# A change to a kernel

A Trainium2 kernel in raw Bass. Each change is traced through the code before it is run; then its result is given, and at the end why.

## The inputs

From the reference program:

~~~python
kernel_name = 'mk_vit_tower_cls_d1_tok_img1024_r4_862ef4'
~~~

The reference program's inputs, by name, type and shape:

~~~text
x: float32 [16, 3, 128, 128]
cls_tok: float32 [1, 1, 256]
L0_tok_W: float32 [256, 768]
L0_tok_b: float32 [256]
L0_attn_qkv_w: float32 [256, 768]
L0_attn_qkv_b: float32 [768]
L0_attn_out_w: float32 [256, 256]
L0_attn_out_b: float32 [256]
L0_attn_g_attn: float32 [256]
L0_attn_b_attn: float32 [256]
L0_attn_g1: float32 [256]
L0_attn_b1: float32 [256]
L0_attn_g2: float32 [256]
L0_attn_b2: float32 [256]
L0_attn_w_ctx: float32 [256, 256]
L0_attn_w_x: float32 [256, 256]
L0_attn_b_inl: float32 [256]
L0_attn_ff_w1: float32 [256, 1024]
L0_attn_ff_b1: float32 [1024]
L0_attn_ff_w2: float32 [1024, 256]
L0_attn_ff_b2: float32 [256]
L0_ffn_gate_w: float32 [8, 256]
L0_ffn_gate_b: float32 [8]
L0_ffn_w1: float32 [8, 256, 1024]
L0_ffn_b1: float32 [8, 1024]
L0_ffn_w2: float32 [8, 1024, 256]
L0_ffn_b2: float32 [8, 256]
~~~

## The kernel

This version passes the check below. Parts that the changes do not touch are left out, as marked.

~~~python
from contextlib import ExitStack
# ... lines 2 to 7 stand in the diff
ACT = mybir.ActivationFunctionType
AX_X = mybir.AxisListType.X
P = 128
IMG = 16
PATCHES = 64
SEQ = PATCHES + 1
TOK = IMG * SEQ
D = 256
KD = D // P
KPATCH = 768 // P
NCH = 4
CI = IMG // NCH
CT = CI * SEQ
CP = CI * PATCHES
H = 16
HD = D // H
HG = H // KD
HB = 4
FF = 1024
KF = FF // P
# ... lines 28 to 30 left out
E = 8
EH = 1024
KE = EH // P
WE = KD * EH + KE * D
NT = -(-TOK // P)
LAST = TOK - (NT - 1) * P
TP = NT * P
SLOT_TILES = (2 * TOK + E * (P - 1)) // P
CAP = NT * P
ALL_TILES = (E - 1) * NT + SLOT_TILES - (TOK // P)
ROUTED = ((0, 2 * CT // P), (2 * CT // P, NT))
XR = 4
NEG = -3.0e38
VEC = (("tok_b", KD), ("cls", KD), ("g_attn", KD), ("b_attn", KD), ("g1", KD), ("b1", KD), ("g2", KD), ("b2", KD),
       ("b_inl", KD), ("qk_b", 2 * KD), ("out_b", KD), ("ff_b1", KF), ("ff_b2", KD), ("moe_b1", E * KE))
# ... lines 46 to 62 left out
def vit_block(nc, patches, tok_w, qkv_w, out_w, ctx_w, x_w, ff1_w, ff2_w, moe_w, gate_w, vec, v_b, gate_b, moe_b2,
              out):
    slots = nc.dram_tensor("slots", (ALL_TILES * P, 2), F32, kind="Internal").ap()
    tokens = nc.dram_tensor("tokens", (TOK + P, D), F32, kind="Internal").ap()
    acc = nc.dram_tensor("acc", (TOK + P, D), F32, kind="Internal").ap()
    with ExitStack() as ctx:
        def sb(name, shape, dt=F32):
            return ctx.enter_context(nc.sbuf_tensor(name, shape, dt))
        def sem(name):
            return ctx.enter_context(nc.semaphore(name))
        def carve(flat, at, *dims):
            n = 1
            for d in dims:
                n *= d
            names = "abcd"[:len(dims)]
            view = flat[:, at:at + n].rearrange(f"p ({' '.join(names)}) -> p {' '.join(names)}",
                                                **dict(zip(names, dims)))
            return view, at + n
        W = sb("W", [P, E * WE])
        at = (E - 1) * WE
        wtok, at = carve(W, at, KPATCH, D)
        wqkv, at = carve(W, at, KD, 3 * D)
        wout, at = carve(W, at, KD, D)
        wctx, at = carve(W, at, KD, D)
        at = (E - 2) * WE
        wff1, at = carve(W, at, KD, FF)
        wff2, at = carve(W, at, KF, D)
        qk, _ = carve(W, (E - 3) * WE, 2, 2 * KD, 2 * SEQ)
        wx = sb("wx", [P, KD, D])
        wxd = sb("wxd", [P, KD, D])
        gate_t = sb("gate_t", [P, KD, E])
        vecs = sb("vecs", [P, NVEC])
        vec_at, at = {}, 0
        for name, n in VEC:
            vec_at[name] = at
            at += n
        def vcol(name, m=0, n=1):
            return vecs[:, vec_at[name] + m:vec_at[name] + m + n]
# ... lines 101 to 109 stand in the diff
        rT, _ = carve(arena, 3 * KD * TOK, KD, TOK)
        xc = sb("xc", [P, 2, KD, CT])
        sq = sb("sq", [P, 2, KD, CT])
        rs = sb("rs", [P, 2, CT])
        pe, u = xc, sq
        pt = [carve(arena, (2 + i) * KD * TOK, KPATCH, CP)[0] for i in range(2)]
        kx = [carve(arena, (2 * KD + i) * TOK, KD, HG, SEQ)[0] for i in range(2)]
        ex, pT = [], []
        at = 3 * KD * TOK
        for i in range(2):
            view, at = carve(arena, at, HG, SEQ)
            ex.append(view)
        for i in range(2):
            view, at = carve(arena, at, 2, HB * SEQ)
            pT.append(view)
        fh = [carve(arena, (2 + i) * KD * TOK, KF, CT)[0] for i in range(2)]
        at = KD * TOK
        sh, va = [], []
        for i in range(2):
            view, at = carve(arena, at, HG, SEQ)
            sh.append(view)
        for i in range(2):
            view, at = carve(arena, at, H, HD + 1)
            va.append(view)
        att, at = carve(arena, at, H, HD)
        assert at <= 2 * KD * TOK
        xi = sb("xi", [P, 2, KD, 2 * SEQ])
        ffb_buf = xi[:, :, :, :].rearrange("p a b s -> p (a b s)").rearrange("p (k t) -> p k t", k=KD)
        mx = sb("mx", [P, 2, HG])
        rc = sb("rc", [P, H])
        rows = [carve(arena, KD * TOK + t * D, D)[0] for t in range(NT - 1)]
# ... lines 141 to 151 stand in the diff
        ident = sb("ident", [P, P])
        identb = sb("identb", [P, P], BF16)
        maskb = sb("maskb", [P, HB, SEQ], BF16)
        mean_m = sb("mean_m", [P, P])
        ones = sb("ones", [P, P])
        below = sb("below", [P, P])
        head_of = sb("head_of", [P, HG])
        eps = sb("eps", [P, 1])
        before = sb("before", [P, E, E])
        iw = sb("iw", [P, 2 * NT + SLOT_TILES + 2 * E], I32)
        fw = sb("fw", [P, 2 * NT + SLOT_TILES + 2 * E])
        multiples, at = carve(fw, 0, NT)
        token_no, at = carve(fw, at, NT)
        tile_no, at = carve(fw, at, SLOT_TILES)
        rank, at = carve(fw, at, E)
        region, at = carve(fw, at, E)
        valid = sb("valid", [P, NT])
        zero = sb("zero", [P, D])
        empty = sb("empty", [ALL_TILES, P, 2])
        pairs = sb("pairs", [P, 2, NT, 2])
        info = sb("info", [P, SLOT_TILES, 2])
# ... lines 173 to 182 left out
        past_k = sb("past_k", [P, SLOT_TILES, E - 1])
# ... lines 184 to 187 left out
        te_k = sb("te_k", [P, SLOT_TILES, E - 1])
        te = sb("te", [P, SLOT_TILES])
        tile_expert = sb("tile_expert", [P, SLOT_TILES], I32)
        tb = sb("tb", [P, SLOT_TILES])
        tile_base = sb("tile_base", [P, SLOT_TILES], I32)
        gates = sb("gates", [P, NT, E])
        b1t = sb("b1t", [P, 2, KE])
        PS = ctx.enter_context(nc.psum_tensor("PS", [P, 8, 512], F32))
        S = {n: sem(n) for n in (
            "l_tok", "l_pt0", "l_pt1", "l_pt2", "l_pt3", "l_vec", "l_qkv", "l_mid", "l_ff1", "l_ff2", "l_rows",
            "l_moe", "l_moe_late", "slots_empty", "acc_dummies",
            "c_pool", "c_int", "c_dve", "c_pe", "wxd",
            "tok", "h", "cls", "v2a", "v2", "rstd2_ln", "rstd2", "x0", "xna", "xnb", "xn",
            "xi", "qk", "qkev", "kx0", "kx1", "v", "vev", "scores", "mx", "sh", "ex", "T", "pT", "PV", "rc", "att",
            "aT", "attn",
            "o", "ctx", "x1", "z", "u", "e", "xs", "p9", "r",
# ... lines 204 to 210 stand in the diff
        n1 = Norm(sem, "n1", x0T, S["x1"], 1, (6,), (7,))
        n2 = Norm(sem, "n2", x0T, S["x2"], 1, (0, 1), (2, 3))
        n3 = Norm(sem, "n3", hT, S["hp"], 1, (0,), (1,))
        def chunk(c):
            return slice(c * CT, (c + 1) * CT)
        def over_k(ap, n):
            return ap.unsqueeze(1).broadcast_to([P, KD, n])
        def attention_steps(eng, step):
            step(0, 0, 0)
            with eng.Fori(0, IMG // CI - 1) as c:
                for j in range(CI):
                    step(c * CI + (1 + j), (1 + j) % CI, c * (CI // 2) + (2 + j) // 2)
# ... lines 223 to 234 stand in the diff
        def _(sp):
            sp.dma_start(wtok, tok_w).then_inc(S["l_tok"], 16)
            for c in range(2):
                sp.dma_start(pt[c % 2], patches[c]).then_inc(S[f"l_pt{c}"], 16)
            sp.dma_start(vecs[:, :], vec).then_inc(S["l_vec"], 16)
            sp.dma_start(wqkv, qkv_w).then_inc(S["l_qkv"], 16)
            sp.dma_start(vb_rows[:, :], v_b.broadcast_to([P, D])).then_inc(S["l_rows"], 16)
            sp.dma_start(gb_rows[:, :], gate_b.broadcast_to([P, E])).then_inc(S["l_rows"], 16)
            sp.dma_start(b2_rows[:, :], moe_b2).then_inc(S["l_rows"], 16)
            sp.dma_start(gate_t[:, :, :], gate_w).then_inc(S["l_rows"], 16)
            for c in range(2, NCH):
                sp.wait_ge(S["tok"], c - 1)
                sp.dma_start(pt[c % 2], patches[c]).then_inc(S[f"l_pt{c}"], 16)
            sp.dma_start(wout, out_w).then_inc(S["l_mid"], 16)
# ... lines 249 to 252 left out
            for e in range(E - 3):
                sp.dma_start(W[:, e * WE:(e + 1) * WE], moe_w[e]).then_inc(S["l_moe"], 16)
            sp.wait_ge(S["scores"], 2 * IMG)
            sp.dma_start(W[:, (E - 3) * WE:(E - 2) * WE], moe_w[E - 3]).then_inc(S["l_moe"], 16)
            sp.wait_ge(S["z"], NCH)
            sp.dma_start(W[:, (E - 1) * WE:E * WE], moe_w[E - 1]).then_inc(S["l_moe_late"], 16)
# ... lines 259 to 261 left out
            for t in range(*ROUTED[0]):
                token_rows(t, "tokens_a")
            sp.wait_ge(S["f2"], KD * NCH)
            sp.dma_start(W[:, (E - 2) * WE:(E - 1) * WE], moe_w[E - 2]).then_inc(S["l_moe_late"], 16)
            for t in range(*ROUTED[1]):
                token_rows(t, "tokens_b")
            sp.wait_ge(S["tile_expert"], 1)
            sp.wait_ge(S["scattered"], 16 * 2 * NT)
            for i in range(SLOT_TILES):
                base = sp.value_load(tile_base[0:1, i:i + 1], min_val=0, max_val=(ALL_TILES - 1) * P)
                if i >= XR:
                    sp.wait_ge(S[f"info{i % XR}"], 16 * (i // XR))
                sp.dma_start(info[:, i, :], slots[bass.ds(base, P), :]).then_inc(S[f"info{i % XR}"], 16)
            sp.wait_ge(S["acc_add"], 16 * SLOT_TILES)
            sp.dma_start(out, acc[0:TOK, :]).then_inc(S["out_done"], 16)
            sp.wait_ge(S["out_done"], 16)
        @block.gpsimd
        def _(pool):
# ... lines 280 to 290 left out
            link(pool.memset(ident[:, :], 0.0))
            pool.affine_select(out=ident[:, :], in_=ident[:, :], compare_op=ALU.not_equal, fill=1.0, base=0,
# ... lines 293 to 303 left out
            link(pool.iota(empty[:, :, 1].bitcast(I32), pattern=[[1, P]], base=TOK, channel_multiplier=0))
            pool.dma_start(slots.rearrange("(t p) c -> t (p c)", p=P),
                           empty[:, :, :].rearrange("t p c -> t (p c)")).then_inc(S["slots_empty"], 16)
            pool.dma_start(acc[TOK:TOK + P, :], zero[:, :]).then_inc(S["acc_dummies"], 16)
            pool.dma_start(tokens[CAP:TOK + P, :], zero[0:TOK + P - CAP, :]).then_inc(S["acc_dummies"], 16)
            pool.iota(iw[:, 0:NT], pattern=[[P, NT]], base=0, channel_multiplier=0)
            pool.iota(iw[:, NT:2 * NT], pattern=[[P, NT]], base=0, channel_multiplier=1)
            pool.iota(iw[:, 2 * NT:2 * NT + SLOT_TILES], pattern=[[1, SLOT_TILES]], base=0, channel_multiplier=0)
            pool.iota(iw[:, 2 * NT + SLOT_TILES:2 * NT + SLOT_TILES + E], pattern=[[-1, E]], base=E,
                      channel_multiplier=0)
            pool.iota(iw[:, 2 * NT + SLOT_TILES + E:], pattern=[[CAP, E]], base=0,
                      channel_multiplier=0).then_inc(S["c_int"], 1)
            def pair_in(p, pp):
                pool.wait_ge(S["xn"], 2 * p + 2)
                if not isinstance(p, int) or p >= 2:
                    pool.wait_ge(S["v"], 2 * p - 2)
                pool.tensor_copy(xi[:, pp, :, :], nT[:, :, bass.ds(p * (2 * SEQ), 2 * SEQ)]).then_inc(S["xi"], 2)
            def keys_out(n, pos, p):
                pool.wait_ge(S["qkev"], 2 * p + 2)
                if not isinstance(n, int) or n >= 2:
# ... lines 324 to 333 left out
            def step(i, pos, p):
                if pos % 2 == 1 and (not isinstance(i, int) or i + 3 < IMG):
                    pair_in(p + 1, (pos + 3) // 2 % 2)
                if not isinstance(i, int) or i + 1 < IMG:
                    keys_out(i + 1, (pos + 1) % CI, p)
            attention_steps(pool, step)
            def r_of(n, c):
                pool.wait_ge(S["p9"], n)
                pool.wait_ge(S["xs"], n)
                pool.tensor_tensor(rT[:, :, chunk(c)], pe[:, c % 2, :, :], xsT[:, :, chunk(c)],
                                   ALU.subtract).then_inc(S["r"], 1)
# ... lines 345 to 351 left out
            for batch, (first, behind) in enumerate(ROUTED):
                pool.wait_ge(S["pairs"], batch + 1)
                pool.wait_ge(S["slot_no"], batch + 1)
                for t in range(first, behind):
                    n = P if t < NT - 1 else LAST
                    for k in range(2):
                        pool.indirect_dma_start(
                            out=slots, out_offset=bass.IndirectOffsetOnAxis(ap=slot_i[0:n, k, t:t + 1], axis=0),
                            in_=pairs[0:n, k, t, :], in_offset=None,
                        ).then_inc(S["scattered"], 16)
            def gather(i):
                pool.wait_ge(S[f"info{i % XR}"], 16 * (i // XR + 1))
                if i >= XR:
                    pool.wait_ge(S["xt"], i - XR + 1)
                pool.indirect_dma_start(
                    out=xin[:, i % XR, :], out_offset=None, in_=tokens,
                    in_offset=bass.IndirectOffsetOnAxis(ap=info[:, i, 1:2].bitcast(I32), axis=0),
                ).then_inc(S[f"xin{i % XR}"], 16)
            def add_rows(i):
                pool.wait_ge(S["yev"], i + 1)
                if i > 0:
                    pool.wait_ge(S["acc_add"], 16 * i)
                pool.indirect_dma_start(
                    out=acc, out_offset=bass.IndirectOffsetOnAxis(ap=info[:, i, 1:2].bitcast(I32), axis=0),
                    in_=yt[:, i % 2, :], in_offset=None, compute_op=ALU.add,
                ).then_inc(S["acc_add"], 16)
            pool.wait_ge(S["acc_dummies"], 16 * 2)
            pool.wait_ge(S["tokens_a"], 16 * (ROUTED[0][1] - ROUTED[0][0]))
            pool.wait_ge(S["tokens_b"], 16 * (ROUTED[1][1] - ROUTED[1][0]))
            pool.wait_ge(S["fh"], KF * NCH)
            pool.wait_ge(S["f2"], KD * NCH)
            for i in range(XR - 1):
# ... lines 384 to 386 left out
            for i in range(SLOT_TILES):
                if i + XR - 1 < SLOT_TILES:
                    gather(i + XR - 1)
                add_rows(i)
        @block.tensor
        def _(pe_):
            mm = pe_.matmul
            def norm_mean(n, c):
# ... lines 395 to 398 left out
                for k in range(KD):
                    last = mm(PS[:, bank, 0:CT], mean_m[:, :], n.source[:, k, chunk(c)], start=k == 0,
                              stop=k == KD - 1)
                last.then_inc(n.mean, 1)
            def norm_var(n, c):
# ... lines 404 to 407 left out
                for k in range(KD):
                    last = mm(PS[:, bank, 0:CT], mean_m[:, :], sq[:, c % 2, k, :], start=k == 0, stop=k == KD - 1)
# ... lines 410 to 412 left out
            def embed(c):
# ... lines 414 to 416 left out
                for m in range(KD):
                    for k in range(KPATCH):
                        last = mm(PS[:, 2 * (c % 2) + m, 0:CP], wtok[:, k, m * P:(m + 1) * P], pt[c % 2][:, k, :],
# ... lines 420 to 430 left out
            def half_in(n, pos):
                pe_.wait_ge(S["xi"], n + 1)
                if not isinstance(n, int) or n >= 1:
                    pe_.wait_ge(S["qkev"], n)
                for i in range(KD):
                    m = pos % 2 * KD + i
                    for k in range(KD):
                        last = mm(PS[:, QK_BANK, i * 2 * SEQ:(i + 1) * 2 * SEQ], wqkv[:, k, m * P:(m + 1) * P],
                                  xi[:, pos // 2, k, :], start=k == 0, stop=k == KD - 1)
                last.then_inc(S["qk"], 1)
            def values(n, pos):
                if not isinstance(n, int) or n >= 2:
                    pe_.wait_ge(S["att"], n - 1)
                for k in range(KD):
                    last = mm(PS[0:SEQ, V_BANK, 0:D], xi[:, pos // 2, k, pos % 2 * SEQ:(pos % 2 + 1) * SEQ],
                              wqkv[:, k, 2 * D:3 * D], start=k == 0, stop=k == KD - 1)
                last.then_inc(S["v"], 1)
            def scores(n, pos, g):
                pe_.wait_ge(S["kx0"] if g == 0 else S["kx1"], n + 1)
                if not isinstance(n, int) or n >= 1:
                    pe_.wait_ge(S["sh"], 2 * n + g - 1)
                for b in range(2):
                    bank = PS[0:SEQ, 2 * g + b, 0:HB * SEQ]
                    mm(bank, identb[0:SEQ, 0:SEQ], maskb[0:SEQ, :, :].rearrange("p h s -> p (h s)"), start=True,
                       stop=False)
                    last = mm(bank, qk[:, pos // 2, g, pos % 2 * SEQ:(pos % 2 + 1) * SEQ],
# ... lines 457 to 459 left out
            def transposes(n, g):
                pe_.wait_ge(S["ex"], 2 * n + g + 1)
                if g == 1 or not isinstance(n, int) or n >= 1:
                    pe_.wait_ge(S["pT"], 2 * n + g)
                if g == 1 and (not isinstance(n, int) or n >= 1):
                    pe_.wait_ge(S["attn"], n)
                for h in range(HG):
                    last = pe_.transpose(PS[0:SEQ, T_BANK + h // HB, (h % HB) * SEQ:(h % HB + 1) * SEQ],
                                         ex[g][0:SEQ, h, :], ident[0:SEQ, 0:SEQ])
                last.then_inc(S["T"], 1)
            def weighted(n, par, g, last_image):
                pe_.wait_ge(S["pT"], 2 * n + g + 1)
                pe_.wait_ge(S["vev"], n + 1 if last_image else n + 2)
                for h in range(HG):
                    a = (g * HG + h) * (HD + 1)
                    last = mm(PS[0:SEQ, V_BANK, a:a + HD + 1],
                              pT[g][0:SEQ, h // HB, (h % HB) * SEQ:(h % HB + 1) * SEQ],
                              va[par][0:SEQ, g * HG + h, :], start=True, stop=True)
                last.then_inc(S["PV"], 1)
            def output_transposed(n):
                pe_.wait_ge(S["att"], n + 1)
                pe_.wait_ge(S["pT"], 2 * n + 2)
                for m in range(KD):
                    a = HB * SEQ + m * SEQ
                    last = pe_.transpose(PS[:, T_BANK + 1, a:a + SEQ],
                                         att[0:SEQ, m * HG:(m + 1) * HG, :].rearrange("p h d -> p (h d)"),
                                         ident[0:SEQ, 0:SEQ])
# ... lines 487 to 496 left out
            def step(i, pos, p):
                more = not isinstance(i, int) or i + 1 < IMG
                after = (pos + 1) % CI
                if not isinstance(i, int) or i + 3 < IMG:
                    half_in(i + 3, (pos + 3) % CI)
                transposes(i, 0)
                if more:
                    if isinstance(i, int) and i == 0:
                        pe_.wait_ge(S["vev"], 1)
                    values(i + 1, after)
                if not isinstance(i, int) or i > 0:
                    output_transposed(i - 1)
                for g in range(KD):
                    if g > 0:
                        transposes(i, g)
                    if more:
                        scores(i + 1, after, g)
                    weighted(i, pos % 2, g, not more)
            attention_steps(pe_, step)
            output_transposed(IMG - 1)
            def project(c):
                pe_.wait_ge(S["attn"], CI * (c + 1))
                if c >= 1:
                    pe_.wait_ge(S["ctx"], c)
                for m in range(KD):
                    for k in range(KD):
                        last = mm(PS[:, 4 + m, 0:CT], wout[:, k, m * P:(m + 1) * P], nT[:, k, chunk(c)],
                                  start=k == 0, stop=k == KD - 1)
                last.then_inc(S["o"], 1)
            def drive(c, w, rhs, begin):
                for m in range(KD):
                    for k in range(KD):
                        last = mm(PS[:, 2 * c + m, 0:CT], w[:, k, m * P:(m + 1) * P], rhs[:, k, chunk(c)],
                                  start=begin and k == 0, stop=not begin and k == KD - 1, skip_group_check=True)
                return last
            def context(c):
                pe_.wait_ge(S["ctx"], c + 1)
                drive(c, wctx, nT, True).then_inc(S["z"], 1)
# ... lines 535 to 550 left out
            pe_.wait_ge(S["ctx"], NCH)
# ... lines 552 to 564 left out
            def ff_in(c, m):
# ... lines 566 to 570 left out
                for k in range(KD):
                    last = mm(PS[:, 4 + i % 2, 0:CT], wff1[:, k, m * P:(m + 1) * P], xsT[:, k, chunk(c)],
                              start=k == 0, stop=k == KD - 1)
                last.then_inc(S["f1"], 1)
            def ff_out(c, m):
# ... lines 576 to 579 left out
                for k in range(KF):
                    last = mm(PS[:, 6 + m, 0:CT], wff2[:, k, m * P:(m + 1) * P], fh[c % 2][:, k, :], start=k == 0,
# ... lines 582 to 607 left out
            def route_tile(t):
                pe_.wait_ge(n3.done, min((t * P + P - 1) // CT + 1, NCH))
                for k in range(KD):
                    last = mm(PS[:, 2, t * E:(t + 1) * E], nT[:, k, t * P:(t + 1) * P], gate_t[:, k, :],
                              start=k == 0, stop=k == KD - 1)
                last.then_inc(S["logit"], 1)
            def row_tile(t):
                if t >= 2:
                    pe_.wait_ge(S["rowev"], t - 1)
                for k in range(KD):
                    last = pe_.transpose(PS[:, 3 + t % 2 * 2, k * P:(k + 1) * P], nT[:, k, t * P:(t + 1) * P],
                                         ident[:, :])
                last.then_inc(S["rowT"], 1)
            def ranks_and_counts(batch):
                pe_.wait_ge(S["member"], batch + 1)
                first, behind = ROUTED[batch]
                mem = member[:, first:behind, :].rearrange("p t e -> p (t e)")
                mm(PS[:, 2, (NT + first) * E:(NT + behind) * E], below[:, :], mem, start=True, stop=True)
                mm(PS[:, 2, (2 * NT + first) * E:(2 * NT + behind) * E], ones[:, :], mem, start=True, stop=True
                   ).then_inc(S["cum"], 1)
            pe_.wait_ge(S["l_rows"], 16 * 4)
            for t in range(*ROUTED[0]):
# ... lines 630 to 632 left out
            for t in range(*ROUTED[0]):
# ... lines 634 to 640 left out
            def gates_transposed(batch):
                pe_.wait_ge(S["gates"], batch + 1)
                for t in range(*ROUTED[batch]):
                    n = P if t < NT - 1 else LAST
                    last = pe_.transpose(PS[0:E, 4 + t // 8, (t % 4) * P:(t % 4) * P + n],
                                         gates[0:n, t, :], ident[0:n, 0:n])
                last.then_inc(S["gTt"], 1)
            def residual_row(t):
# ... lines 649 to 652 left out
                for k in range(KD):
                    to = PS[0:n, bank, k * P:(k + 1) * P]
                    mm(to, gT[0:E, t * P:t * P + n], b2_rows[:, k * P:(k + 1) * P], start=True, stop=False)
                    last = mm(to, hT[:, k, t * P:t * P + n], ident[:, :], start=False, stop=True)
                last.then_inc(S["hrow"], 1)
# ... lines 658 to 665 left out
            for t in range(*ROUTED[1]):
                route_tile(t)
            for t in range(*ROUTED[1]):
                row_tile(t)
            ranks_and_counts(1)
            pe_.wait_ge(S["rowev"], NT)
            gates_transposed(1)
            pe_.wait_ge(S["gTev"], 2)
            for t in range(4, NT):
                residual_row(t)
            def input_tile(i, ring, lap):
                pe_.wait_ge(S[f"xin{ring}"], 16 * (lap + 1))
                if not isinstance(i, int) or i >= 1:
                    pe_.wait_ge(S["xtev"], i)
                for k in range(KD):
                    last = pe_.transpose(PS[:, 5, k * P:(k + 1) * P], xin[:, ring, k * P:(k + 1) * P], ident[:, :])
                last.then_inc(S["xt"], 1)
# ... lines 683 to 705 stand in the diff
                if not isinstance(i, int) or i >= 1:
                    pe_.wait_ge(S["yev"], i)
                for m in range(KE):
                    last = mm(PS[:, 4, 0:D], hid[:, m, :], W[:, bass.ds(w + (KD * EH + m * D), D)],
                              start=m == 0, stop=m == KE - 1)
                last.then_inc(S["l2"], 1)
            pe_.wait_ge(S["l_moe"], 16 * (E - 2))
            pe_.wait_ge(S["l_moe_late"], 16 * 2)
            pe_.wait_ge(S["tile_expert"], 1)
            input_tile(0, 0, 0)
# ... lines 716 to 722 stand in the diff
                    input_tile(i + 2, (ring + 2) % XR, lap + (ring + 2) // XR)
                layer2(i)
            expert_steps(pe_, expert_step)
        @block.scalar
        def _(act):
            f = act.activation
            def norm_square(n, c):
                act.wait_ge(n.centered, c + 1)
                f(sq[:, c % 2, :, :], xc[:, c % 2, :, :], ACT.Square).then_inc(n.squared, 1)
            def norm_rstd(n, c):
                act.wait_ge(n.var, c + 1)
                if c >= 2:
                    act.wait_ge(n.done, c - 1)
                f(rs[:, c % 2, :], PS[:, n.var_banks[c % len(n.var_banks)], 0:CT], ACT.Ln,
# ... lines 737 to 742 left out
            for s in range(NCH + 2):
                if s < NCH:
                    act.wait_ge(S["tok"], s + 1)
                    for m in range(KD):
                        to = hT[:, m, chunk(s)].rearrange("p (i t) -> p i t", i=CI)[:, :, 1:SEQ]
                        last = f(to, PS[:, 2 * (s % 2) + m, 0:CP].rearrange("p (i t) -> p i t", i=CI), ACT.Identity,
# ... lines 749 to 752 left out
                if 0 <= s - 2 < NCH:
# ... lines 754 to 756 left out
                    f(sq[:, c % 2, 0, :], sq[:, c % 2, 0, :], ACT.Ln, bias=eps[:, 0:1]).then_inc(S["rstd2_ln"], 1)
                    act.wait_ge(S["rstd2_ln"], c + 1)
                    f(sq[:, c % 2, 0, :], sq[:, c % 2, 0, :], ACT.Exp, scale=-0.5).then_inc(S["rstd2"], 1)
            def probabilities(n, g):
                act.wait_ge(S["sh"], 2 * n + g + 1)
                if not isinstance(n, int) or n >= 1:
                    act.wait_ge(S["T"], 2 * n + g - 1)
                f(ex[g][0:SEQ, :, :], sh[g][0:SEQ, :, :], ACT.Exp, scale=float(HD) ** -0.5).then_inc(S["ex"], 1)
            def copy_transposed(n, g):
                act.wait_ge(S["T"], 2 * n + g + 1)
                if g == 0 and (not isinstance(n, int) or n >= 1):
                    act.wait_ge(S["aT"], n)
                if not isinstance(n, int) or n >= 1:
                    act.wait_ge(S["PV"], 2 * n + g - 1)
                f(pT[g][0:SEQ, :, :], PS[0:SEQ, 4:6, 0:HB * SEQ], ACT.Copy).then_inc(S["pT"], 1)
            def copy_output(n):
                act.wait_ge(S["aT"], n + 1)
                f(nT[:, :, bass.ds(n * SEQ, SEQ)],
                  PS[:, 5, HB * SEQ:(HB + KD) * SEQ].rearrange("p (k s) -> p k s", k=KD), ACT.Copy
# ... lines 776 to 778 left out
            def step(i, pos, p):
                copy_transposed(i, 0)
                if not isinstance(i, int) or i > 0:
                    copy_output(i - 1)
                copy_transposed(i, 1)
                if not isinstance(i, int) or i + 1 < IMG:
                    for g in range(KD):
                        probabilities(i + 1, g)
            attention_steps(act, step)
            copy_output(IMG - 1)
            def project_out(c):
                act.wait_ge(S["o"], c + 1)
                for m in range(KD):
                    last = f(nT[:, m, chunk(c)], PS[:, 4 + m, 0:CT], ACT.Identity, bias=vcol("out_b", m))
                last.then_inc(S["ctx"], 1)
# ... lines 794 to 814 left out
            def decay(n, c, first):
# ... lines 816 to 818 left out
                f(pe[:, c % 2, :, :], eT[:, :, chunk(c)], ACT.Copy, scale=1.0 - DT).then_inc(S["p9"], 1)
# ... lines 820 to 863 left out
            def row_out(t):
                act.wait_ge(S["rowT"], t + 1)
                f(rows[t], PS[:, 3 + t % 2 * 2, 0:D], ACT.Copy).then_inc(S["rowev"], 1)
            def exponentials(batch):
                act.wait_ge(S["shifted"], batch + 1)
                part = pr[:, ROUTED[batch][0]:ROUTED[batch][1], :]
                f(part, part, ACT.Exp).then_inc(S["exp"], 1)
            def gates_out(batch):
                act.wait_ge(S["gTt"], batch + 1)
                act.wait_ge(S["f2"], KD * NCH)
                for a, b, bank in (((0, 4 * P, 4),), ((4 * P, 8 * P, 4), (8 * P, TOK, 5)))[batch]:
                    last = f(gT[0:E, a:b], PS[0:E, bank, 0:b - a], ACT.Copy)
                last.then_inc(S["gTev"], 1)
            def residual_row_out(t):
                n = P if t < NT - 1 else LAST
                act.wait_ge(S["hrow"], t + 1)
# ... lines 880 to 883 left out
                f(hrow[0:n, t % 2, :], PS[0:n, 6 + t % 2, 0:D], ACT.Copy).then_inc(S["hrowev"], 1)
                act.wait_ge(S["hrowev"], t + 1)
                act.dma_start(acc[t * P:t * P + n, :], hrow[0:n, t % 2, :]).then_inc(S[f"acc_set{t % 2}"], 16)
            exponentials(0)
            ff_bias(2)
            for t in range(*ROUTED[0]):
                row_out(t)
            ff_bias(3, (0,))
            norm_square(n3, 2)
            ff_bias(3, (1,))
            norm_rstd(n3, 2)
            gates_out(0)
            norm_square(n3, 3)
            residual_row_out(0)
            norm_rstd(n3, 3)
            for t in range(1, 4):
                residual_row_out(t)
            exponentials(1)
            for t in range(*ROUTED[1]):
                row_out(t)
# ... lines 904 to 923 stand in the diff
            dve.memset(mean_m[:, :], 1.0 / D)
            dve.memset(ones[:, :], 1.0)
            dve.memset(eps[:, :], EPS).then_inc(S["c_dve"], 1)
            dve.wait_ge(S["l_vec"], 16)
            for m in range(KD):
                to = hT[:, m, :].rearrange("p (i t) -> p i t", i=IMG)[:, :, 0]
                last = dve.tensor_copy(to, vcol("cls", m).broadcast_to([P, IMG]))
            last.then_inc(S["cls"], 1)
            def norm_center(n, c):
                dve.wait_ge(n.mean, c + 1)
                tt(xc[:, c % 2, :, :], n.source[:, :, chunk(c)],
                   over_k(PS[:, n.mean_banks[c % len(n.mean_banks)], 0:CT], CT), ALU.subtract
                   ).then_inc(n.centered, 1)
            def norm_out(n, c, dst, affine=None):
                dve.wait_ge(n.rstd, c + 1)
                ins = tt(dst[:, :, chunk(c)], xc[:, c % 2, :, :], over_k(rs[:, c % 2, :], CT), ALU.mult)
# ... lines 940 to 948 left out
            for s in range(1, NCH + 2):
                if s - 1 < NCH:
                    norm_center(n0, s - 1)
                if s == 1:
                    dve.wait_ge(S["c_int"], 1)
                    dve.tensor_copy(fw[:, :], iw[:, :])
                    dve.tensor_copy(identb[:, :], ident[:, :]).then_inc(S["c_dve"], 1)
# ... lines 956 to 959 left out
                    ts(valid[:, :], token_no, float(TOK), None, ALU.is_lt).then_inc(S["c_dve"], 1)
                if s >= 2:
# ... lines 962 to 964 left out
                    tt(sq[:, c % 2, 0, :], r, r, ALU.mult).then_inc(S["v2a"], 1)
                    dve.wait_ge(S["v2a"], c + 1)
                    tt(sq[:, c % 2, 0, :], sq[:, c % 2, 0, :], var, ALU.mult).then_inc(S["v2"], 1)
                    tt(x0T[:, :, chunk(c)], xc[:, c % 2, :, :], over_k(r, CT), ALU.mult).then_inc(n0.done, 1)
                    dve.wait_ge(n0.done, c + 1)
                    dve.wait_ge(S["rstd2"], c + 1)
                    tt(nT[:, :, chunk(c)], x0T[:, :, chunk(c)], over_k(sq[:, c % 2, 0, :], CT), ALU.mult
                       ).then_inc(S["xna"], 1)
                    dve.wait_ge(S["xna"], c + 1)
                    for m in range(KD):
                        last = ts(nT[:, m, chunk(c)], nT[:, m, chunk(c)], vcol("g_attn", m), vcol("b_attn", m),
                                  ALU.mult, ALU.add)
                    last.then_inc(S["xn"], CI)
            def half_out(n, pos):
                dve.wait_ge(S["qk"], n + 1)
                if not isinstance(n, int) or n >= 4:
                    dve.wait_ge(S["scores"], 2 * n - 4 - pos % 2 * 2)
                m = pos % 2 * KD
                tt(qk[:, pos // 2, m:m + KD, :], PS[:, 6, 0:KD * 2 * SEQ].rearrange("p (m s) -> p m s", m=KD),
                   vcol("qk_b", m, KD).unsqueeze(2).broadcast_to([P, KD, 2 * SEQ]), ALU.add
                   ).then_inc(S["qkev"], 1)
            def keys_out(n, pos, p):
                dve.wait_ge(S["qkev"], 2 * p + 2)
                if not isinstance(n, int) or n >= 2:
                    dve.wait_ge(S["scores"], 2 * n - 2)
                half = pos % 2 * SEQ
                tt(kx[pos % 2][:, 0, :, :],
                   qk[:, pos // 2, KD, half:half + SEQ].unsqueeze(1).broadcast_to([P, HG, SEQ]),
                   head_of[:, :].unsqueeze(2).broadcast_to([P, HG, SEQ]), ALU.mult).then_inc(S["kx0"], 1)
            def values_out(n, par):
                dve.wait_ge(S["v"], n + 1)
                tt(va[par][0:SEQ, :, 0:HD], PS[0:SEQ, 7, 0:D].rearrange("p (h d) -> p h d", h=H),
                   vb_rows[0:SEQ, :].rearrange("p (h d) -> p h d", h=H), ALU.add).then_inc(S["vev"], 1)
            def less_max(n, g):
# ... lines 999 to 1002 left out
                if not isinstance(n, int) or n >= 1:
                    dve.wait_ge(S["ex"], 2 * n + g - 1)
                tt(sh[g][0:SEQ, :, :].rearrange("p (b h) s -> p b h s", b=2), score,
                   mx[0:SEQ, g, :].rearrange("p (b h) -> p b h", b=2).unsqueeze(3).broadcast_to([SEQ, 2, HB, SEQ]),
                   ALU.subtract).then_inc(S["sh"], 1)
            def normalize(n):
# ... lines 1009 to 1012 left out
                if not isinstance(n, int) or n >= 1:
                    dve.wait_ge(S["aT"], n)
                tt(att[0:SEQ, :, :], o[:, :, 0:HD], rc[0:SEQ, :].unsqueeze(2).broadcast_to([SEQ, H, HD]), ALU.mult
# ... lines 1016 to 1026 left out
            def step(i, pos, p):
                after = (pos + 1) % CI
                if not isinstance(i, int) or i > 0:
                    normalize(i - 1)
                if not isinstance(i, int) or i + 1 < IMG:
                    keys_out(i + 1, after, p)
                if not isinstance(i, int) or i + 3 < IMG:
                    half_out(i + 3, (pos + 3) % CI)
                if not isinstance(i, int) or i + 1 < IMG:
                    values_out(i + 1, after % 2)
                    for g in range(KD):
                        less_max(i + 1, g)
            attention_steps(dve, step)
            normalize(IMG - 1)
            def add_attention(c):
                dve.wait_ge(S["ctx"], c + 1)
                tt(x0T[:, :, chunk(c)], x0T[:, :, chunk(c)], nT[:, :, chunk(c)], ALU.add).then_inc(S["x1"], 1)
# ... lines 1044 to 1057 left out
            def advance(n, c, first):
                dve.wait_ge(S["u"], n)
                if first:
                    tt(eT[:, :, chunk(c)], u[:, c % 2, :, :], xsT[:, :, chunk(c)], ALU.subtract).then_inc(S["e"], 1)
                else:
                    dve.wait_ge(S["r"], n - NCH)
                    tt(eT[:, :, chunk(c)], u[:, c % 2, :, :], rT[:, :, chunk(c)], ALU.add).then_inc(S["e"], 1)
# ... lines 1065 to 1073 left out
            for c in range(NCH):
                dve.wait_ge(S["xs"], (ITERS - 1) * NCH + c + 1)
                tt(x0T[:, :, chunk(c)], x0T[:, :, chunk(c)], xsT[:, :, chunk(c)], ALU.add).then_inc(S["x2"], 1)
# ... lines 1077 to 1084 left out
            def residual(c):
                dve.wait_ge(S["ffb"], KD * (c + 1))
                tt(x0T[:, :, chunk(c)], x0T[:, :, chunk(c)], ffb_buf[:, :, :], ALU.add).then_inc(S["x3"], 1)
                dve.wait_ge(S["x3"], c + 1)
                tt(hT[:, :, chunk(c)], hT[:, :, chunk(c)], x0T[:, :, chunk(c)], ALU.add).then_inc(S["hp"], 1)
            dve.wait_ge(S["z"], NCH)
            dve.memset(nT[:, :, TOK:TP], 0.0)
            residual(0)
            norm_center(n3, 0)
            norm_out(n3, 0, nT)
            residual(1)
            norm_center(n3, 1)
            norm_out(n3, 1, nT)
# ... lines 1098 to 1103 left out
            def choose(batch):
                first, behind = ROUTED[batch]
# ... lines 1106 to 1111 left out
                link(tt(p, PS[:, 2, first * E:behind * E].rearrange("p (t e) -> p t e", t=n),
                        gb_rows[:, :].unsqueeze(1).broadcast_to([P, n, E]), ALU.add))
                link(reduce(s9[:, 0, b], p, AX_X, ALU.max))
                tt(p, p, over_e(s9[:, 0, b]), ALU.subtract).then_inc(S["shifted"], 1)
# ... lines 1116 to 1118 left out
                link(tt(p, p, over_e(s9[:, 2, b]), ALU.mult))
                for k in range(2):
                    top = s9[:, 3 + k, b]
                    link(reduce(top, p, AX_X, ALU.max))
                    link(tt(s_, p, over_e(top), ALU.is_equal))
                    link(tt(s_, s_, rank.unsqueeze(1).broadcast_to([P, n, E]), ALU.mult))
                    link(reduce(s9[:, 5, b], s_, AX_X, ALU.max))
                    link(tt(oh[k][:, b, :], s_, over_e(s9[:, 5, b]), ALU.is_equal))
# ... lines 1127 to 1129 left out
                link(tt(s_, oh[0][:, b, :], oh[1][:, b, :], ALU.add))
                tt(member[:, b, :], s_, over_e(valid[:, b]), ALU.mult).then_inc(S["member"], 1)
# ... lines 1132 to 1134 left out
            def place(batch):
                first, behind = ROUTED[batch]
# ... lines 1137 to 1143 left out
                for t in range(first, behind):
                    link(tt(pre[:, t + 1, :], PS[:, 2, (2 * NT + t) * E:(2 * NT + t + 1) * E], pre[:, t, :], ALU.add))
                link(tt(s_, PS[:, 2, (NT + first) * E:(NT + behind) * E].rearrange("p (t e) -> p t e", t=n),
                        pre[:, b, :], ALU.add))
                for k in range(2):
                    link(tt(s2, s_, oh[k][:, b, :], ALU.mult))
                    link(reduce(slot_f[:, k, b], s2, AX_X, ALU.add))
                dve.tensor_copy(slot_i[:, :, b], slot_f[:, :, b]).then_inc(S["slot_no"], 1)
            def gates_by_expert(batch):
                b = slice(*ROUTED[batch])
                n = ROUTED[batch][1] - ROUTED[batch][0]
                link(tt(scr[:, b, :], oh[0][:, b, :], s9[:, 3, b].unsqueeze(2).broadcast_to([P, n, E]), ALU.mult))
                link(tt(scr2[:, b, :], oh[1][:, b, :], s9[:, 4, b].unsqueeze(2).broadcast_to([P, n, E]), ALU.mult))
                tt(gates[:, b, :], scr[:, b, :], scr2[:, b, :], ALU.add).then_inc(S["gates"], 1)
# ... lines 1158 to 1163 left out
            norm_out(n3, 2, nT)
            norm_center(n3, 3)
            norm_out(n3, 3, nT)
# ... lines 1167 to 1169 left out
            link(tt(scr[:, 0, :], pre[:, NT, :], region, ALU.subtract))
            link(tt(tiles_k[:, :, :], scr[:, 0, :].unsqueeze(2).broadcast_to([P, E, NT]),
                    multiples.unsqueeze(1).broadcast_to([P, E, NT]), ALU.is_gt))
            link(reduce(tiles_e[:, :], tiles_k[:, :, :], AX_X, ALU.add))
            link(tt(start_k[:, :, :], before[:, :, :], tiles_e[:, :].unsqueeze(1).broadcast_to([P, E, E]), ALU.mult))
            link(reduce(start_e[:, :], start_k[:, :, :], AX_X, ALU.add))
            link(tt(te_k[:, :, :], start_e[:, 1:E].unsqueeze(1).broadcast_to([P, SLOT_TILES, E - 1]),
                    tile_no.unsqueeze(2).broadcast_to([P, SLOT_TILES, E - 1]), ALU.is_le))
            link(reduce(te[:, :], te_k[:, :, :], AX_X, ALU.add))
            link(ts(past_e[:, :], tiles_e[:, 0:E - 1], -float(P), float(CAP), ALU.mult, ALU.add))
            link(tt(past_k[:, :, :], te_k[:, :, :], past_e[:, :].unsqueeze(1).broadcast_to([P, SLOT_TILES, E - 1]),
                    ALU.mult))
            link(reduce(tb[:, :], past_k[:, :, :], AX_X, ALU.add))
            link(dve.scalar_tensor_tensor(out=tb[:, :], in0=tile_no, scalar=float(P), in1=tb[:, :], op0=ALU.mult,
                                          op1=ALU.add))
            dve.tensor_copy(tile_base[:, :], tb[:, :])
            dve.tensor_copy(tile_expert[:, :], te[:, :]).then_inc(S["tile_expert"], 1)
            def input_out(i, ring):
# ... lines 1188 to 1214 stand in the diff
    return w.reshape(w.shape[0] // P, P, -1).transpose(1, 0, 2)
def columns(b):
    return b.reshape(-1, P).T
def layout(np, a):
    x = a["x"].reshape(IMG, 3, 8, 16, 8, 16).transpose(0, 2, 4, 3, 5, 1).reshape(NCH, CP, KPATCH, P)
    w1 = a["L0_ffn_w1"].reshape(E, KD, P, EH).transpose(0, 2, 1, 3).reshape(E, P, KD * EH)
    w2 = a["L0_ffn_w2"].reshape(E, KE, P, D).transpose(0, 2, 1, 3).reshape(E, P, KE * D)
    qkv_b = a["L0_attn_qkv_b"]
    by_name = {
        "tok_b": a["L0_tok_b"], "cls": a["cls_tok"].reshape(D), "g_attn": a["L0_attn_g_attn"],
        "b_attn": a["L0_attn_b_attn"], "g1": a["L0_attn_g1"], "b1": a["L0_attn_b1"], "g2": a["L0_attn_g2"],
        "b2": a["L0_attn_b2"], "b_inl": a["L0_attn_b_inl"], "qk_b": qkv_b[0:2 * D], "out_b": a["L0_attn_out_b"],
        "ff_b1": a["L0_attn_ff_b1"], "ff_b2": a["L0_attn_ff_b2"], "moe_b1": a["L0_ffn_b1"].reshape(E * EH),
    }
    return {
# ... lines 1230 to 1233 left out
        "moe_w": np.concatenate([w1, w2], axis=2), "gate_w": by_partition(a["L0_ffn_gate_w"].T),
        "vec": np.concatenate([columns(by_name[n]) for n, _ in VEC], axis=1),
        "v_b": qkv_b[2 * D:3 * D].reshape(1, D), "gate_b": a["L0_ffn_gate_b"].reshape(1, E),
        "moe_b2": a["L0_ffn_b2"],
    }
def kernel(**inputs):
# ... lines 1240 to 1244 left out
    for name, a in layout(np, {n: np.asarray(v) for n, v in inputs.items()}).items():
        a = np.ascontiguousarray(a)
        arrays[name] = a
        args[name] = nc.dram_tensor(name, a.shape, F32, kind="ExternalInput").ap()
    out = nc.dram_tensor("out", (TOK, D), F32, kind="ExternalOutput").ap()
    vit_block(nc, out=out, **args)
    result = run_bass_kernel_spmd(nc, [arrays], core_ids=[0])
    return result.results[0]["out"].reshape(IMG, SEQ, D)
~~~

## The check

Each version is built for the chip and then run in the instruction-level simulator with its race detector on. The run must end, and the outputs must be finite and agree with the reference within bounds. A version can fail by a data race, a semaphore race, a deadlock, NaN or inf, wrong values, a read of memory that it has not written, or a refusal by the build. The simulator fills memory that was never written with NaN and refuses most reads of bytes that still belong to an earlier tile.

## Change 1, to the kernel above

~~~diff
--- before.py
+++ after.py
@@ -2,6 +2,7 @@
 import concourse.bass as bass
 from concourse import mybir
 F32 = mybir.dt.float32
+F32R = mybir.dt.float32r
 BF16 = mybir.dt.bfloat16
 I32 = mybir.dt.int32
 ALU = mybir.AluOpType
@@ -101,9 +102,20 @@
         vb_rows = sb("vb_rows", [P, D])
         gb_rows = sb("gb_rows", [P, E])
         b2_rows = sb("b2_rows", [E, D])
-        hT = sb("hT", [P, KD, TOK])
-        nT = sb("nT", [P, KD, TP])
-        arena = sb("arena", [P, 4 * KD * TOK])
+        first_use = ctx.enter_context(ExitStack())
+        def shared(name, shape):
+            return first_use.enter_context(nc.sbuf_tensor(name, shape, F32))
+        hT = shared("hT", [P, KD, TOK])
+        nT = shared("nT", [P, KD, TP])
+        arena = shared("arena", [P, 4 * KD * TOK])
+        first_use.close()
+        w1 = sb("w1", [P, 2, 2, KD * EH], F32R)
+        own = XR * D + KE * P + TOK
+        before_xt = KD * TOK + KD * TP + 2 * KD * TOK + own - 4 * KD * EH
+        sb("before_xt", [P, before_xt])
+        xt = sb("xt", [P, 2, 2, KD, P], F32R)
+        after_xt = 2 * KD * TOK - own - 4 * KD * P
+        sb("after_xt", [P, after_xt])
         x0T, _ = carve(arena, 0, KD, TOK)
         xsT, _ = carve(arena, KD * TOK, KD, TOK)
         eT, _ = carve(arena, 2 * KD * TOK, KD, TOK)
@@ -141,11 +153,9 @@
         rows.append(sq[:, 0, 0, 0:D])
         at = 2 * KD * TOK
         xin, at = carve(arena, at, XR, D)
-        xt, at = carve(arena, at, 2, KD, P)
         hid, at = carve(arena, at, KE, P)
         gT, at = carve(arena, at, TOK)
         assert at <= 4 * KD * TOK
-        zs = sq[:, :, :, :].rearrange("p a b c -> p (a b c)")[:, 0:EH]
         y_flat = xc[:, :, :, :].rearrange("p a b c -> p (a b c)")
         hrow, at = carve(y_flat, 0, 2, D)
         yt, at = carve(y_flat, at, 2, D)
@@ -204,7 +214,7 @@
             "x2", "f1", "fh", "f2", "ffb", "x3", "hp",
             "logit", "shifted", "exp", "rowT", "rowev", "route", "member", "cum", "gates", "gTt", "gTev", "hrow", "hrowev", "acc_set0", "acc_set1",
             "slot_no", "pairs", "numbers", "tokens_a", "tokens_b", "info0", "info1", "info2", "info3", "tile_expert", "scattered",
-            "xin0", "xin1", "xin2", "xin3", "xt", "xtev", "l1", "zev", "hid", "b1t", "hrelu", "l2", "yev", "acc_add", "out_done",
+            "xin0", "xin1", "xin2", "xin3", "xt", "xtu", "xtev", "l1", "w1u", "w1l", "b1t", "hrelu", "l2", "yev", "acc_add", "out_done",
         )}
         n0 = Norm(sem, "n0", hT, S["h"], 1, (4, 5), (6, 7))
         n0.var_used = S["v2"]
@@ -223,12 +233,11 @@
             for i in range(IMG - 3, IMG):
                 step(i, i % CI, (i + 1) // 2)
         def expert_steps(eng, step):
-            for i in range(2):
-                step(i, i, 0)
+            step(0, 0, 0)
             with eng.Fori(0, SLOT_TILES // XR - 1) as r:
                 for j in range(XR):
-                    step(r * XR + (2 + j), (2 + j) % XR, r + (2 + j) // XR)
-            for i in range(SLOT_TILES - 2, SLOT_TILES):
+                    step(r * XR + (1 + j), (1 + j) % XR, r + (1 + j) // XR)
+            for i in range(SLOT_TILES - 3, SLOT_TILES):
                 step(i, i % XR, i // XR)
         block = ctx.enter_context(nc.Block())
         @block.sync
@@ -683,23 +692,19 @@
             def expert_of(i):
                 return pe_.value_load(tile_expert[0:1, bass.ds(i, 1)], min_val=0, max_val=E - 1)
             def layer1(i, ring):
-                w = expert_of(i) * WE
+                par = ring % 2
                 pe_.wait_ge(S["xtev"], i + 1)
-                if not isinstance(i, int) or i >= 1:
-                    pe_.wait_ge(S["zev"], i)
-                for h in range(EH // 512):
-                    for k in range(KD):
-                        last = mm(PS[:, h, :], xt[:, ring % 2, k, :], W[:, bass.ds(w + (k * EH + h * 512), 512)],
-                                  start=k == 0, stop=k == KD - 1)
+                pe_.wait_ge(S["w1l"], i + 1)
+                if not isinstance(i, int) or i >= 2:
+                    pe_.wait_ge(S["hrelu"], i - 1)
+                for m in range(KE):
+                    to = PS[:, 2 * par + m // 4, (m % 4) * P:(m % 4 + 1) * P]
+                    parts = [(w, x, k) for k in range(KD) for w, x in ((0, 0), (0, 1), (1, 0))]
+                    for n, (w, x, k) in enumerate(parts):
+                        a = k * EH + m * P
+                        last = mm(to, w1[:, 1 - par, w, a:a + P], xt[:, par, x, k, :], start=n == 0,
+                                  stop=n == len(parts) - 1)
                 last.then_inc(S["l1"], 1)
-            def hidden_transposed(i):
-                pe_.wait_ge(S["zev"], i + 1)
-                if not isinstance(i, int) or i >= 1:
-                    pe_.wait_ge(S["hrelu"], i)
-                for m in range(KE):
-                    last = pe_.transpose(PS[:, 2 + m // 4, (m % 4) * P:(m % 4 + 1) * P], zs[:, m * P:(m + 1) * P],
-                                         ident[:, :])
-                last.then_inc(S["hid"], 1)
             def layer2(i):
                 w = expert_of(i) * WE
                 pe_.wait_ge(S["hrelu"], i + 1)
@@ -716,7 +721,6 @@
             input_tile(1, 1, 0)
             layer1(0, 0)
             def expert_step(i, ring, lap):
-                hidden_transposed(i)
                 if not isinstance(i, int) or i + 1 < SLOT_TILES:
                     layer1(i + 1, (ring + 1) % XR)
                 if not isinstance(i, int) or i + 2 < SLOT_TILES:
@@ -904,20 +908,37 @@
             gates_out(1)
             for t in range(4, NT):
                 residual_row_out(t)
-            def relu(i, ring, lap):
-                e = act.value_load(tile_expert[0:1, bass.ds(i, 1)], min_val=0, max_val=E - 1)
+            def expert_of(i):
+                return act.value_load(tile_expert[0:1, bass.ds(i, 1)], min_val=0, max_val=E - 1)
+            def weights_upper(i, ring):
+                w = expert_of(i) * WE
+                if not isinstance(i, int) or i >= 2:
+                    act.wait_ge(S["l1"], i - 1)
+                f(w1[:, 1 - ring % 2, 0, :], W[:, bass.ds(w, KD * EH)], ACT.Copy).then_inc(S["w1u"], 1)
+            def relu(i, ring):
+                e = expert_of(i)
                 f(b1t[:, ring % 2, :], vecs[:, bass.ds(e * KE + vec_at["moe_b1"], KE)], ACT.Copy
                   ).then_inc(S["b1t"], 1)
                 act.wait_ge(S["b1t"], i + 1)
-                act.wait_ge(S["hid"], i + 1)
+                act.wait_ge(S["l1"], i + 1)
                 if not isinstance(i, int) or i > 0:
                     act.wait_ge(S["l2"], i)
                 for m in range(KE):
-                    last = f(hid[:, m, :], PS[:, 2 + m // 4, (m % 4) * P:(m % 4 + 1) * P], ACT.Relu,
+                    last = f(hid[:, m, :], PS[:, 2 * (ring % 2) + m // 4, (m % 4) * P:(m % 4 + 1) * P], ACT.Relu,
                              bias=b1t[:, ring % 2, m:m + 1])
                 last.then_inc(S["hrelu"], 1)
             act.wait_ge(S["tile_expert"], 1)
-            expert_steps(act, relu)
+            act.wait_ge(S["l_moe"], 16 * (E - 2))
+            act.wait_ge(S["l_moe_late"], 16 * 2)
+            for i in range(2):
+                weights_upper(i, i)
+            def expert_step(i, ring, lap):
+                relu(i, ring)
+                if isinstance(i, int) and i == 0:
+                    weights_upper(2, 2)
+                if not isinstance(i, int) or i + 3 < SLOT_TILES:
+                    weights_upper(i + 3, (ring + 3) % XR)
+            expert_steps(act, expert_step)
         @block.vector
         def _(dve):
             tt, ts = dve.tensor_tensor, dve.tensor_scalar
@@ -1188,27 +1209,36 @@
                 dve.wait_ge(S["xt"], i + 1)
                 if not isinstance(i, int) or i >= 2:
                     dve.wait_ge(S["l1"], i - 1)
-                dve.tensor_copy(xt[:, ring % 2, :, :], PS[:, 5, 0:D].rearrange("p (k t) -> p k t", k=KD)
-                                ).then_inc(S["xtev"], 1)
-            def hidden_out(i):
-                dve.wait_ge(S["l1"], i + 1)
-                if not isinstance(i, int) or i >= 1:
-                    dve.wait_ge(S["hid"], i)
-                dve.tensor_copy(zs.rearrange("p (b n) -> p b n", b=2), PS[:, 0:2, :]).then_inc(S["zev"], 1)
+                x = PS[:, 5, 0:D].rearrange("p (k t) -> p k t", k=KD)
+                upper, lower = xt[:, ring % 2, 0, :, :], xt[:, ring % 2, 1, :, :]
+                dve.tensor_copy(upper, x).then_inc(S["xtu"], 1)
+                dve.wait_ge(S["xtu"], i + 1)
+                tt(lower, x, upper.bitcast(F32), ALU.subtract).then_inc(S["xtev"], 1)
+            def weights_lower(i, ring):
+                w = dve.value_load(tile_expert[0:1, bass.ds(i, 1)], min_val=0, max_val=E - 1) * WE
+                dve.wait_ge(S["w1u"], i + 1)
+                upper, lower = w1[:, 1 - ring % 2, 0, :], w1[:, 1 - ring % 2, 1, :]
+                tt(lower, W[:, bass.ds(w, KD * EH)], upper.bitcast(F32), ALU.subtract).then_inc(S["w1l"], 1)
             def gated(i, ring):
                 gate = info[:, i, 0:1] if isinstance(i, int) else info[:, bass.ds(i, 1), 0].rearrange("p o -> p o")
                 dve.wait_ge(S["l2"], i + 1)
                 if not isinstance(i, int) or i >= 2:
                     dve.wait_ge(S["acc_add"], 16 * (i - 1))
                 ts(yt[:, ring % 2, :], PS[:, 4, 0:D], gate, None, ALU.mult).then_inc(S["yev"], 1)
+            dve.wait_ge(S["tokens_a"], 16 * (ROUTED[0][1] - ROUTED[0][0]))
+            dve.wait_ge(S["tokens_b"], 16 * (ROUTED[1][1] - ROUTED[1][0]))
+            weights_lower(0, 0)
+            dve.wait_ge(S["hrow"], NT)
+            weights_lower(1, 1)
             input_out(0, 0)
             input_out(1, 1)
-            hidden_out(0)
             def expert_step(i, ring, lap):
-                if not isinstance(i, int) or i + 1 < SLOT_TILES:
-                    hidden_out(i + 1)
                 if not isinstance(i, int) or i + 2 < SLOT_TILES:
                     input_out(i + 2, (ring + 2) % XR)
+                if isinstance(i, int) and i == 0:
+                    weights_lower(2, 2)
+                if not isinstance(i, int) or i + 3 < SLOT_TILES:
+                    weights_lower(i + 3, (ring + 3) % XR)
                 gated(i, ring)
             expert_steps(dve, expert_step)
 def by_partition(w):
~~~

### Trace

1. Hunks, in order.
 - F32R dtype is added.
 - `hT`, `nT` and `arena` go on an inner stack that closes at once. `w1`, `before_xt`, `xt` and `after_xt` then take the same bytes.
 - `xt` leaves the arena carve and `zs` goes.
 - Semaphores `hid` and `zev` go; `xtu`, `w1u` and `w1l` come.
 - `expert_steps` peels 1 trip in front and 3 behind.
 - PE: `layer1` writes hidden units directly to banks `2*par + m//4` from split weights. `hidden_transposed` goes.
 - ACT: `weights_upper` is added, and `relu` reads the parity banks.
 - DVE: `input_out` splits x, `weights_lower` is added, `hidden_out` goes, and waits on `tokens_a`, `tokens_b` and `hrow` are added.

2. Does the overlay add up? TOK=1040, NT=9, TP=1152.
 - hT is 2080 words, nT 2304 and arena 8320, 12704 in all.
 - `w1` is 2·2·2048=8192; `own` is 1024+1024+1040=3088; `before_xt` is 2080+2304+4160+3088-8192=3440.
 - `xt` starts at 11632, which is arena word 7248, exactly where the carve of `gT` ends. It takes 1024 words, `after_xt` takes 48, and the total is 12704. The space is unchanged and `xt` misses xin, hid and gT.

3. What does `w1` cover?
 - Slot 1 (tile 0, from `1 - ring % 2`): upper is words 4096..6144, the nT tail and arena 0..1760 (x0T). Lower is arena 1760..3808, the x0T tail and rows 0 to 6 (rows start at arena 2080, 256 each).
 - Slot 0 (tile 1): upper is hT 0..2048; lower is the last 32 words of hT and nT 0..2016.

4. Are the old owners finished?
 - Upper(0) and upper(1) follow `residual_row_out(8)` on ACT, whose `act.wait_ge(S["hrow"], t + 1)` is 9. By then PE has passed its row transposes and its last hT read.
 - The last x0T use is the hT add in `residual`, counted by `hp`, which precedes n3 and those PE reads.
 - Lower(0) overwrites rows read by DMA; the waits 16·4 on `tokens_a` and 16·5 on `tokens_b` demand full counts.
 - Lower(1) overwrites nT after `dve.wait_ge(S["hrow"], NT)`. These reuses are ordered.
 - `xt` covers old fh[1] bytes, whose PE reads precede the input transposes in PE order; `input_out` waits `xt` at 1.

5. Are the weights loaded? ACT waits `l_moe` 16·6 and `l_moe_late` 16·2. SP issues 5+1 and 2 such DMAs. DVE's data read of W follows `w1u`, so it inherits those waits.

6. Loop trips: SLOT_TILES=3096//128=24. Trip 0, Fori(0,5) giving tiles 1..20, then 21..23 make 24. At i=20, i+3=23 is the last weight tile; tiles 21 to 23 load none. Ring of i=1 is 1 and of i=4 is 0, lap 1, consistent with `input_tile`.

7. Can the new chain deadlock? At step 0, PE `layer1(1)` needs `w1l` 2 and `xtev` 2, both from DVE's prologue. ACT upper(2) needs `l1` 1 and upper(3) needs `l1` 2, which that layer1 gives. DVE lower(3) needs `w1u` 4, then `gated(0)` needs `l2` 1, which PE reaches through `hrelu` 1. At middle i=10, upper(13) needs `l1` 12 from `layer1(11)`, which needs `hrelu` 10 and `w1l` 12, both earlier. At i=23 only `relu`, `layer2` and `gated` remain on ACT, PE and DVE. No cycle appears.

8. PSUM and slot reuse: tile i uses banks 0,1 or 2,3 by parity. `layer1(i)` waits `hrelu` i-1, so `relu(i-2)` has read them. Each m group completes its 6 matmuls before the next start clears the bank's bits, which matches the Trainium skill's page on PSUM (bits are cleared, not data). Upper(i) waits `l1` i-1, so `layer1(i-2)` is done with the slot, and its `w1l` wait covers lower(i-2)'s read of upper. `relu(i)` waits `l2` i for `hid`. The removed `hid` and `zev` waits guarded `zs` and the old banks, which have no use left.

9. Are the new operands legal? Both matmul operands are F32R, written as F32R by ACT or DVE. `tt(lower, x, upper.bitcast(F32), ...)` has one PSUM input, and `dve.wait_ge(S["xtu"], i + 1)` stands between write and read. The three products upper·upper, upper·lower and lower·upper keep precision near fp32.

10. Who writes each value that a new `value_load` reads? PE and ACT wait `tile_expert` 1 first. On DVE the new load is new to this engine. The order is:
 - `dve.tensor_copy(tile_expert[:, :], te[:, :]).then_inc(S["tile_expert"], 1)`
 - waits on `tokens_a` and `tokens_b`
 - in `weights_lower(0, 0)`: `dve.value_load(tile_expert[0:1, bass.ds(i, 1)], ...)`
 - only then `dve.wait_ge(S["w1u"], i + 1)`.

11. Do the token waits order that load behind the copy? SP issues `token_rows` for both batches before its own `sp.wait_ge(S["tile_expert"], 1)`, so `tokens_b` at 80 says nothing about the copy. The `w1u` wait would, through ACT, but it comes after the load. No DVE wait on `tile_expert` stands between, and `def input_out` directly follows the copy.

12. Does same-engine order close it? The Trainium skill's VectorE page says that the drain does not make a same-engine read-after-write safe, with stale operands measured and a semaphore as a remedy. The kernel follows that elsewhere: `link(...)` chains and `act.wait_ge(S["b1t"], i + 1)`. So the load for tile 0 can read `tile_expert` while the copy is in flight. A stale value would pick a wrong expert's lower weights, or an unwritten number. Load 1 follows the `w1u` wait of load 0 and is ordered.

13. Weighing: reuse of bytes, banks, counts and loop bounds holds. The one open pair is the DVE copy into `tile_expert` and DVE's first `value_load` of it, with no semaphore between on any schedule. The forecast is that the race detector reports it as a data race; the doubt is whether a register load on the writing engine is treated as ordered.

Verdict before the run: it fails with a data race (chance of passing: 30 in 100).

### Result

The version failed with a data race.

~~~text
RaceCondition: Single-core race (core 0)
READ(tile_expert) without proper synchronization with prior op WRITE(tile_expert) which is DVE instruction #389, but this READ is only synchronized with DVE instructions through #387.
Prior Instruction I-4817 : DVE TensorCopy out=[dt.int32@tile_expert_set:[[24, 128], [1, 24]]] in=[dt.float32@te_set:[[24, 128], [1, 24]]]  update:S[tile_expert]++1
Current Instruction I-4821 : DVE TensorLoad wait:S[tokens_b]>=80 out=[R[DVE_tmp_load_tile_expert_4820]] in=[dt.int32@tile_expert_set:[[24, 1], [1, 1]]] 
~~~

## Trying a fix

Steps 10 to 12 found this: instruction #389, I-4817, is the copy into `tile_expert`, and I-4821 is the load in `weights_lower(0, 0)`, ordered only through #387 and carrying the `tokens_b` wait at 80. A wait on `tile_expert` at 1 must precede that load.

~~~diff
--- before.py
+++ after.py
@@ -1228,4 +1228,5 @@
             dve.wait_ge(S["tokens_a"], 16 * (ROUTED[0][1] - ROUTED[0][0]))
             dve.wait_ge(S["tokens_b"], 16 * (ROUTED[1][1] - ROUTED[1][0]))
+            dve.wait_ge(S["tile_expert"], 1)
             weights_lower(0, 0)
             dve.wait_ge(S["hrow"], NT)
~~~

The copy raises `tile_expert` by 1 on completion, so the wait orders it before the first load, and program order carries that to all later loads on the same engine. The copy stands earlier on DVE, so the wait cannot deadlock, and no count or space changes. The remaining risk is a second fault that the first one hid, in the overlay of `w1` and `xt`, the split products or the loop waits, none of which the failed run settled. Chance of passing: 77 in 100.

The patched version passed the check.

The run confirms that one wait on the copy's completion, placed before the first load on DVE, clears the reported race, and that no second fault was hidden behind it in the simulator; it was not run on a chip. The patch cures the fault and keeps the whole change. It gives up only a start of that load before the copy completes. The printed code shows no other load that needs mending.

## Why change 1 failed

The rule comes from the message, and the Trainium skill's VectorE page agrees: program order on that engine does not make a read after a write safe. Before the change the printed DVE code had no load of `tile_expert`, and PE and ACT waited on its semaphore. On a chip a load ahead of the landed copy would read stale bytes and could pick the wrong lower weights.

The trace in hindsight. Steps 10 to 12 decided it, and they hold. The last sentence of step 8 is loose, since banks 0 to 3 stay in use and are now guarded by the `hrelu` wait that the step names earlier. The overlay recounts to 12704 words and the tiles to 24. Step 4's claim about the row DMAs rests partly on the left-out body of `token_rows`. The result settles step 13's doubt: the checker does not treat a register load on the writing engine as ordered. The pass of the patched version supports steps 2 to 9 in the simulator only.

To carry over. When a change adds a `value_load` on the engine that computed the value, check that before the load this engine waits on the completion semaphore of the producer or of a later compute instruction on that engine, or on one that another engine raises only after such a wait, or that an explicit drain of this engine stands between; unrelated DMA waits, or a wait placed after the load, do not order it.
